# A change to a kernel

A Trainium2 kernel in raw Bass. Each change is traced through the code before it is run; then its result is given, and at the end why.

## The inputs

The reference program's inputs, by name, type and shape:

~~~text
x: float32 [6250, 32]
src: int32 [200000]
dst: int32 [200000]
edge_attr_3: float32 [200000, 3]
edge_attr_32: float32 [200000, 32]
L0_gnn_W: float32 [512, 32]
L0_gnn_b: float32 [32]
L1_gnn_w: float32 [4, 32, 32]
L1_gnn_fc_w: float32 [1, 64]
L1_gnn_fc_b: float32 [1]
L1_gnn_bias: float32 [32]
L2_gnn_W1a: float32 [32, 128]
L2_gnn_b1a: float32 [128]
L2_gnn_W2a: float32 [128, 32]
L2_gnn_b2a: float32 [32]
L2_gnn_W1b: float32 [32, 128]
L2_gnn_b1b: float32 [128]
L2_gnn_W2b: float32 [128, 32]
L2_gnn_b2b: float32 [32]
L3_gnn_lin0_w: float32 [32, 32]
L3_gnn_lin0_b: float32 [32]
L3_gnn_en1_w: float32 [128, 32]
L3_gnn_en1_b: float32 [128]
L3_gnn_en2_w: float32 [1024, 128]
L3_gnn_en2_b: float32 [1024]
L3_gnn_conv_bias: float32 [32]
L3_gnn_gru_wih: float32 [96, 32]
L3_gnn_gru_whh: float32 [96, 32]
L3_gnn_gru_bih: float32 [96]
L3_gnn_gru_bhh: float32 [96]
~~~

## The kernel

This version passes the check below. Parts that the changes do not touch are left out, as marked.

~~~python
import concourse.bass as bass
from concourse import mybir
from contextlib import ExitStack
F32 = mybir.dt.float32
I32 = mybir.dt.int32
ALU = mybir.AluOpType
ACT = mybir.ActivationFunctionType
AXX = mybir.AxisListType.X
P = 128
D = 32
ROW = 40
W_SRC, W_DST, W_SLO, W_DLO, W_A3, W_A32 = 0, 1, 2, 3, 4, 7
NY = 16
HEADS = 4
EH = 128
STEPS = 6
U = 4
Q = 4
# ... lines 19 to 21 left out
    def __init__(self, engine, sem, base=0):
        self.engine, self.sem, self.base, self.n = engine, sem, base, 0
# ... lines 24 to 35 left out
    k.NP = k.NB * P
# ... lines 37 to 44 left out
    k.NT = (need + body - 1) // body * body
    k.TURNS = k.NT // body
    k.BC = (k.NT + P - 1) // P
    return k
def semaphores(k, ctx, prefix=""):
# ... lines 50 to 54 left out
def rows_of(ap, p=P):
    return ap.rearrange("(b p) f -> p b f", p=p)
def spread(vector, parts=P):
    return vector.rearrange("(a f) -> a f", a=1).to_broadcast([parts, vector.shape[0]])
# ... lines 59 to 62 left out
        last = k.nc.tensor.matmul(flat[:, b * 512:(b + 1) * 512], k.zeros[:, 0:P], k.zeros[:, :],
                                  start=True, stop=True)
    last.then_inc(done, 1)
def layernorm_relu(k, step, x, h, big, small, squares_summed, scaled):
    v = k.nc.vector
    wide = [P, k.NB, D]
# ... lines 69 to 84 left out
        sb = lambda n, s, d=F32: ctx.enter_context(nc.sbuf_tensor(n, s, d))
        sem = semaphores(k, ctx)
# ... lines 87 to 102 left out
        block = ctx.enter_context(nc.Block())
# ... lines 104 to 136 left out
        def _(act):
            layernorm_root(k, act, small, squares_summed, scaled)
            act.wait_ge(pad_made, 3)
            n = Q * Q
            for s in range(2):
                view = k.edges[s].rearrange("(p c t) w -> p c (t w)", p=P, c=n)
                for c in range(n):
                    act.dma_start(view[:, c, :], pad[:, :, :].rearrange("p t w -> p (t w)")).then_inc(padded, 16)
            act.wait_ge(padded, 2 * n * 16)
# ... lines 146 to 161 left out
        def _(pe):
            pe.wait_ge(consts, 5)
            pe.wait_ge(loaded, 16 * n_loads[0])
            flip = nc.tensor.transpose
            for c in range(8):
                flip(tp[:, c // 4, c % 4 * P:c % 4 * P + P], en2_rows[:, c, :], k.ident[:, :])
            flip(tp[0:D, 2, 0:EH], en1_rows[:, :], k.ident[:, :])
            for s in range(2):
                flip(tp[0:D, 2, P + s * 96:P + s * 96 + 96], gru_rows[:, s, :], k.ident[0:96, 0:96])
            flip(tp[0:D, 3, 0:D], lin_rows[:, :], k.ident[0:D, 0:D]).then_inc(turned, 1)
# ... lines 172 to 194 left out
def place_edges(k, a):
    nc = k.nc
    T1 = k.TC + 1
    with ExitStack() as ctx:
        sb = lambda n, s, d=F32: ctx.enter_context(nc.sbuf_tensor(n, s, d))
        sem = semaphores(k, ctx)
# ... lines 201 to 209 left out
        last = sb("last", [P, 2, k.NB])
# ... lines 211 to 218 left out
        block = ctx.enter_context(nc.Block())
        @block.sync
        def _(sp):
            sp.wait_ge(cleared, 1)
            for s, name in enumerate(("src", "dst")):
                sp.dma_start(keys[:, s, 0:k.TC], a[name][0:k.TC * P].rearrange("(p t) -> p t", p=P)).then_inc(loaded, 16)
                sp.dma_start(keys[0:k.REM, s, k.TC:T1], column(a[name][k.TC * P:k.E])).then_inc(loaded, 16)
            sp.wait_ge(table, 1)
            with nc.allow_non_contiguous_dma(reason="a small table is turned"):
                sp.dma_start(k.block_dram[:, :].rearrange("s (c p) -> p s c", p=P), of_tile_i[:, :, :]).then_inc(tabled, 16)
            sp.wait_ge(tabled, 16)
            sp.dma_start(k.tile_block[0:1, :, U:U + k.BC * P], k.block_dram.rearrange("(a s) t -> a s t", a=1)).then_inc(tabled, 16)
            sp.wait_ge(tabled, 32)
        @block.gpsimd
        def _(pool):
            step = Steps(pool, numbered)
            step(nc.gpsimd.iota(tile_no[:, :], [[P, k.BC]], base=0, channel_multiplier=1,
                                allow_small_or_imprecise_dtypes=True))
        @block.tensor
        def _(pe):
            pe.wait_ge(counted, 1)
            for s in range(2):
                nc.tensor.matmul(sums[:, s, 0, 0:k.NB], k.ones[:, :], count[:, s, :], start=True, stop=True)
                done = nc.tensor.matmul(sums[:, s, 1, 0:k.NB], k.below[:, :], count[:, s, :], start=True, stop=True)
            done.then_inc(summed, 1)
        @block.vector
        def _(dve):
# ... lines 246 to 265 left out
            for s in range(2):
# ... lines 267 to 274 left out
                wide = [P, k.BC, k.NB]
# ... lines 276 to 298 left out
def sort_edges(k, a):
    nc = k.nc
    C = 11
    turns = k.TC // (2 * C)
    assert turns * 2 * C == k.TC
    with ExitStack() as ctx:
        sb = lambda n, s, d=F32: ctx.enter_context(nc.sbuf_tensor(n, s, d))
        sem = semaphores(k, ctx)
        attr3 = sb("attr3", [P, k.TC + 1, 3])
        rows = [sb(f"rows{h}", [P, C, ROW]) for h in range(2)]
        to = [sb(f"to{h}", [P, 2, C], I32) for h in range(2)]
        loaded = sem("attr3_in")
        attr_in = [sem(f"attr32_in{h}") for h in range(2)]
        packed, free, put, cleared = sem("packed"), sem("rows_free"), sem("placed"), sem("rows_cleared")
        sent = k.sent
        started = sem("scatter_started")
        block = ctx.enter_context(nc.Block())
# ... lines 316 to 318 left out
        def _(sp):
            sp.dma_start(attr3[:, 0:k.TC, :], a["edge_attr_3"][0:k.TC * P, :].rearrange("(p t) f -> p t f", p=P)).then_inc(loaded, 16)
            sp.dma_start(attr3[0:k.REM, k.TC, :], a["edge_attr_3"][k.TC * P:k.E, :]).then_inc(loaded, 16)
            sp.wait_ge(cleared, 2)
            with sp.Fori(0, turns) as i:
                for h in range(2):
                    sp.wait_ge(free, 2 * i + h + 1)
                    sp.dma_start(rows[h][:, :, W_A32:W_A32 + D],
                                 main[:, bass.ds(i * (2 * C) + h * C, C), :]).then_inc(attr_in[h], 16)
            sp.wait_ge(free, 2 * turns + 1)
            sp.dma_start(rows[0][0:k.REM, 0, W_A32:W_A32 + D], a["edge_attr_32"][k.TC * P:k.E, :]).then_inc(attr_in[0], 16)
# ... lines 330 to 365 left out
        def _(act):
            act.sem_inc(free, 2)
            with act.Fori(0, turns) as i:
                for h in range(2):
                    act.wait_ge(sent[h], EACH * i + EACH)
                    act.sem_inc(free, 1)
def read_sorted(k):
    nc = k.nc
    C = k.NT // Q // Q
    with ExitStack() as ctx:
        sb = lambda n, s, d=F32: ctx.enter_context(nc.sbuf_tensor(n, s, d))
        sem = semaphores(k, ctx)
# ... lines 378 to 385 left out
        used, steps, made, stored = sem("sorted_used"), sem("read_steps"), sem("harm_made"), sem("harm_stored")
# ... lines 387 to 389 left out
        block = ctx.enter_context(nc.Block())
        @block.sync
        def _(sp):
            with sp.Fori(0, n // 2) as i:
                for h in range(2):
                    sp.wait_ge(used, 2 * i + h + 1)
                    for s in range(2):
                        sp.dma_start(rows[s][h][:, :, :], view[s][:, bass.ds((2 * i + h) * C, C), :]).then_inc(rows_in[h], 16)
        @block.scalar
        def _(act):
            with act.Fori(0, n // 2) as i:
                for h in range(2):
                    act.wait_ge(squared, 2 * i + h + 1)
                    nc.scalar.activation(t[:, :, 0], t[:, :, 0], ACT.Sqrt).then_inc(rooted, 1)
                    act.wait_ge(made, 2 * i + h + 1)
                    act.dma_start(k.harm_dram.rearrange("p (t j) -> p t j", j=NY)[:, bass.ds((2 * i + h) * C, C), :],
                                  harm[h][:, :, :]).then_inc(stored, 16)
                    act.wait_ge(stored, (2 * i + h + 3) * 16)
# ... lines 408 to 466 left out
def project_nodes(k, name, src, rhs, width, sinks, sink, finish=None, store=None):
    nc, G = k.nc, k.G
    with ExitStack() as ctx:
        sb = lambda n, s, d=F32: ctx.enter_context(nc.sbuf_tensor(f"{name}_{n}", s, d))
        pb = lambda n, s: ctx.enter_context(nc.psum_tensor(f"{name}_{n}", s, F32))
        sem = semaphores(k, ctx, f"{name}_")
        group, flat = sb("group", [P, G, D]), sb("flat", [D, G * P])
        turned_ps, product = pb("turned_ps", [D, 1024]), pb("product", [P, 512])
        copied, turned, flattened = sem("copied"), sem("turned"), sem("flattened")
        multiplied, sunk, steps, stored = sem("multiplied"), sem("sunk"), sem("steps"), sem("stored")
        block = ctx.enter_context(nc.Block())
        @block.gpsimd
        def _(pool):
            with pool.Fori(0, k.NG) as g:
                pool.wait_ge(turned, g + 1)
                nc.gpsimd.tensor_copy(group[:, :, :], src[:, bass.ds(g * G, G), :]).then_inc(copied, 1)
        @block.tensor
        def _(pe):
            pe.sem_inc(turned, 1)
            with pe.Fori(0, k.NG) as g:
                pe.wait_ge(copied, g + 1)
                for j in range(G):
                    last = nc.tensor.transpose(turned_ps[:, j * P:(j + 1) * P], group[:, j, :], k.ident[:, :])
                last.then_inc(turned, 1)
                pe.wait_ge(flattened, g + 1)
                pe.wait_ge(sunk, g + 1)
                for j in range(G):
                    last = nc.tensor.matmul(product[:, j * width:(j + 1) * width], flat[:, j * P:(j + 1) * P],
                                            rhs, start=True, stop=True)
                last.then_inc(multiplied, 1)
        @block.scalar
        def _(act):
            act.sem_inc(multiplied, 1)
            with act.Fori(0, k.NG) as g:
                act.wait_ge(turned, g + 2)
                act.wait_ge(multiplied, g + 1)
                nc.scalar.activation(flat[:, :], turned_ps[:, 0:G * P], ACT.Copy).then_inc(flattened, 1)
        @block.vector
        def _(dve):
            step = Steps(dve, steps)
            dve.sem_inc(sunk, 1)
            taken = product[:, 0:G * width].rearrange("p (j w) -> p j w", w=width)
# ... lines 509 to 519 left out
        def _(sp):
            if store:
                sp.wait_ge(stored, 1)
                for to, what in store:
                    sp.dma_start(rows_of(to), what).then_inc(stored, 16)
                sp.wait_ge(stored, 1 + 16 * len(store))
def harmonic_table(k):
    nc, G = k.nc, k.G
    with ExitStack() as ctx:
        sb = lambda n, s, d=F32: ctx.enter_context(nc.sbuf_tensor(n, s, d))
        sem = semaphores(k, ctx)
        group, flat, wide = sb("t0_group", [P, G, D]), sb("t0_flat", [D, G * P]), sb("t0_wide", [P, 2, G, NY * D])
        turned_ps = ctx.enter_context(nc.psum_tensor("t0_turned", [D, 1024], F32))
        product = ctx.enter_context(nc.psum_tensor("t0_product", [P, 6, 512], F32))
        copied, turned, flattened = sem("t0_copied"), sem("t0_turned_s"), sem("t0_flattened")
        multiplied, taken, stored = sem("t0_multiplied"), sem("t0_taken"), sem("t0_stored")
        out = rows_of(k.harm_table)
        block = ctx.enter_context(nc.Block())
        @block.gpsimd
        def _(pool):
            with pool.Fori(0, k.NG) as g:
                pool.wait_ge(turned, g + 1)
                nc.gpsimd.tensor_copy(group[:, :, :], k.H[:, bass.ds(g * G, G), :]).then_inc(copied, 1)
        @block.tensor
        def _(pe):
            pe.sem_inc(turned, 1)
            pe.sem_inc(taken, 6)
            with pe.Fori(0, k.NG) as g:
                pe.wait_ge(copied, g + 1)
# ... lines 549 to 552 left out
                for j in range(G):
                    pe.wait_ge(taken, g * G + j + (6 if j == 0 else 1))
# ... lines 555 to 557 left out
        def _(act):
            with act.Fori(0, k.NG) as g:
                act.wait_ge(turned, g + 2)
                act.wait_ge(taken, g * G + 6)
                nc.scalar.activation(flat[:, :], turned_ps[:, 0:G * P], ACT.Copy).then_inc(flattened, 1)
        @block.vector
        def _(dve):
            dve.sem_inc(stored, 16)
            for g in range(k.NG):
                if g >= 1:
                    dve.wait_ge(stored, g * 16)
                for j in range(G):
                    dve.wait_ge(multiplied, g * G + j + 1)
                    nc.vector.tensor_copy(wide[:, g % 2, j, :], product[:, j % 6, :]).then_inc(taken, 1)
        @block.sync
        def _(sp):
            for g in range(k.NG):
                sp.wait_ge(taken, 6 + (g + 1) * G)
                sp.dma_start(out[:, g * G:(g + 1) * G, :], wide[:, g % 2, :, :]).then_inc(stored, 16)
                sp.wait_ge(stored, 16 * (g + 2))
def gather(k, pool, s, c, q, free, copied, started, index, table, into, landed, before=0):
    g = k.nc.gpsimd
    pool.wait_ge(free, c + (before + 1))
    g.tensor_copy(index[q][:, :], k.other[s][:, bass.ds(c * U, U)]).then_inc(copied, 1)
    pool.wait_ge(copied, c + (before + 1))
    pool.sem_inc(started, 1)
    for u in range(U):
        g.indirect_dma_start(into[q][:, u, :], None, table,
                             bass.IndirectOffsetOnAxis(ap=index[q][:, u:u + 1], axis=0)).then_inc(landed[q], 16)
def one_hot_away(k, s, c, hot, near):
    for u in range(U):
        last = k.nc.scalar.activation(hot[:, u, :], k.iota[:, :], ACT.Abs, bias=k.neglo[s][:, bass.ds(c * U + u, 1)])
    last.then_inc(near, 1)
# ... lines 591 to 595 left out
def harmonic_layer(k):
    nc, s = k.nc, 1
    with ExitStack() as ctx:
        sb = lambda n, sh, d=F32: ctx.enter_context(nc.sbuf_tensor(n, sh, d))
        pb = lambda n, sh: ctx.enter_context(nc.psum_tensor(n, sh, F32))
        sem = semaphores(k, ctx)
        index = [sb(f"h_index{q}", [P, U], I32) for q in range(Q)]
        got = [sb(f"h_got{q}", [P, U, NY * D]) for q in range(Q)]
        harm = [sb(f"h_harm{q}", [P, U, NY]) for q in range(Q)]
        attr = [sb(f"h_attr{q}", [P, U, D]) for q in range(Q)]
        hot = [sb(f"h_hot{q}", [P, U, P]) for q in range(Q)]
# ... lines 607 to 614 left out
        free, copied, started = sem("h_free"), sem("h_copied"), sem("h_started")
        landed, base = k.landed, k.landed_base
        loaded = [sem(f"h_loaded{q}") for q in range(Q)]
        stored = [sem(f"h_stored{q}") for q in range(Q)]
        near, made, flipped, flat = sem("h_near"), sem("h_made"), sem("h_flipped"), sem("h_flat")
# ... lines 620 to 622 left out
        block = ctx.enter_context(nc.Block())
        @block.sync
        def _(sp):
            with sp.Fori(0, k.TURNS) as i:
                for q in range(Q):
                    c = i * Q + q
                    sp.wait_ge(free, c + 1)
                    sp.dma_start(harm[q][:, :, :], k.harm_dram.rearrange("p (t j) -> p t j", j=NY)[:, bass.ds(c * U, U), :]).then_inc(loaded[q], 16)
                    sp.dma_start(attr[q][:, :, :], rows[:, bass.ds(c * U, U), W_A32:W_A32 + D]).then_inc(loaded[q], 16)
        @block.gpsimd
        def _(pool):
            with pool.Fori(0, k.TURNS) as i:
                for q in range(Q):
                    gather(k, pool, s, i * Q + q, q, free, copied, started, index, k.harm_table, got, landed)
        @block.scalar
        def _(act):
            for q in range(Q):
                act.sem_inc(stored[q], 16)
            with act.Fori(0, k.TURNS) as i:
                for q in range(Q):
# ... lines 643 to 646 left out
                    nc.scalar.activation(turned[q % 2][:, :], turned_ps[q % 2][:, :], ACT.Copy).then_inc(flat, 1)
                    act.wait_ge(near, c + 1)
                    one_hot_of(k, hot[q]).then_inc(made, 1)
                    act.wait_ge(hidden_done, c + 1)
                    act.wait_ge(stored[q], 16 * i + 16)
                    nc.scalar.activation(hidden[q][:, :], hidden_ps[q % 2][:, :], ACT.Relu, bias=k.en1_b[:, 0:1]).then_inc(hidden_made, 1)
                    act.wait_ge(hidden_made, c + 1)
                    act.dma_start(k.hid_dram[:, bass.ds(c * (U * P), U * P)], hidden[q][:, :]).then_inc(stored[q], 16)
            for q in range(Q):
                act.wait_ge(stored[q], 16 * (k.TURNS + 1))
            layernorm_root(k, act, small, squares_summed, scaled)
        @block.tensor
        def _(pe):
            pe.sem_inc(free, Q)
            zero_psum(k, sums, 4, steps)
            with pe.Fori(0, k.TURNS) as i:
                for q in range(Q):
# ... lines 664 to 671 left out
                    pe.wait_ge(made, c + 1)
# ... lines 673 to 678 left out
        def _(dve):
            v = nc.vector
            dve.sem_inc(msg_made, 2)
            with dve.Fori(0, k.TURNS) as i:
                for q in range(Q):
                    c = i * Q + q
                    dve.wait_ge(msg_made, c + 1)
                    dve.wait_ge(landed[q], i * (16 * U) + (base + 16 * U))
# ... lines 687 to 693 left out
                    v.tensor_reduce(msg[q][:, :, :].rearrange("p u o -> p (u o)"),
                                    product[q % 2][:, :, :].rearrange("p u (o j) -> p (u o) j", j=NY), AXX, ALU.add).then_inc(msg_made, 1)
# ... lines 696 to 700 left out
    k.landed_base += 1 * k.TURNS * 16 * U
def attention_tables(k):
    nc = k.nc
    with ExitStack() as ctx:
        sb = lambda n, s, d=F32: ctx.enter_context(nc.sbuf_tensor(n, s, d))
        sem = semaphores(k, ctx)
        least = sb("at_least", [P, 2])
        table = sb("at_table", [P, k.NB, D + HEADS])
        moved = sb("at_moved", [P, k.NB, HEADS])
        row = sb("at_row", [1, 2])
        ps = ctx.enter_context(nc.psum_tensor("at_ps", [P, 512], F32))
        steps, ready, turned, reduced, spread_s, stored = (sem(f"at_{n}") for n in ("steps", "ready", "turned", "reduced", "spread", "stored"))
        half = k.scores[:, :, HEADS:2 * HEADS]
        block = ctx.enter_context(nc.Block())
        @block.vector
        def _(dve):
            v = nc.vector
            step = Steps(dve, steps)
            step(v.tensor_copy(table[:, :, 0:D], k.H[:, :, :]))
            step(v.tensor_copy(table[:, :, D:D + HEADS], half))
            step(v.tensor_copy(moved[:, :, :], half))
            v.tensor_reduce(least[:, 0:1], moved[:, :, :].rearrange("p b h -> p (b h)"), AXX, ALU.min).then_inc(ready, 1)
            dve.wait_ge(turned, 1)
# ... lines 724 to 730 stand in the diff
        def _(pe):
            pe.wait_ge(ready, 1)
            nc.tensor.transpose(ps[0:1, 0:P], least[:, 0:1], k.ident[:, :]).then_inc(turned, 1)
            pe.wait_ge(reduced, 1)
            nc.tensor.matmul(ps[:, 256:257], k.ones[0:1, :], row[0:1, 0:1], start=True, stop=True).then_inc(spread_s, 1)
# ... lines 736 to 766 stand in the diff
                    act.wait_ge(free, c + 1)
                    one_hot_away(k, s, c, hot[q], near)
                    act.wait_ge(near, c + 1)
                    one_hot_of(k, hot[q]).then_inc(made, 1)
        @block.tensor
        def _(pe):
            pe.sem_inc(free, Q)
            with pe.Fori(0, k.TURNS) as i:
# ... lines 775 to 814 stand in the diff
    nc = k.nc
    with ExitStack() as ctx:
        steps = semaphores(k, ctx)("own_steps")
        own_t = ctx.enter_context(nc.sbuf_tensor("own_t", [P, k.NB, HEADS], F32))
        block = ctx.enter_context(nc.Block())
        @block.vector
        def _(dve):
            v = nc.vector
            step = Steps(dve, steps)
            wide = [P, k.NB, HEADS]
            step(v.tensor_scalar(k.own[:, :, 0:HEADS], k.scores[:, :, 0:HEADS], k.fcb[:, 0:1], None, ALU.add))
            step(v.tensor_scalar(own_t[:, :, :], k.most[:, :, :], k.least[:, 0:1], None, ALU.subtract))
            step(v.tensor_tensor(own_t[:, :, :], own_t[:, :, :], k.own[:, :, 0:HEADS], ALU.add))
            step(v.scalar_tensor_tensor(k.own[:, :, HEADS:2 * HEADS], own_t[:, :, :], 0.2, own_t[:, :, :], ALU.mult, ALU.max))
            step(v.memset(k.pooled[:, :, :], 0.0))
def attention_layer(k):
    nc, s, W = k.nc, 0, HEADS * D + HEADS
    with ExitStack() as ctx:
# ... lines 833 to 839 stand in the diff
        score = sb("a_score", [P, 2, U, HEADS])
        load = [sb(f"a_load{q}", [P, U, W]) for q in range(Q)]
# ... lines 842 to 859 stand in the diff
                act.wait_ge(scored, i * Q + (q + 1))
                nc.scalar.activation(load[q % Q][:, :, HEADS * D:W], score[:, q % 2, :, :], ACT.Exp).then_inc(powered, 1)
            def turn(i, first=False):
                for q in range(Q):
                    c = i * Q + q
                    act.wait_ge(free, c + 1)
                    one_hot_away(k, s, c, hot[q], near)
                    act.wait_ge(near, c + 1)
                    one_hot_of(k, hot[q]).then_inc(made, 1)
                    act.wait_ge(turned, c + 1)
                    nc.scalar.activation(cold[q % 2][:, :, :].rearrange("p u e -> p (u e)"), turned_ps[q % 2][:, :], ACT.Copy).then_inc(flat, 1)
                    if q >= 1 or not first:
                        power(i, q - 1)
            turn(0, first=True)
# ... lines 874 to 877 left out
        def _(pe):
            def sum_up(i, q):
                pe.wait_ge(loaded, i * Q + (q + 1))
                pe.wait_ge(added, i * Q + (q + 1))
                for u in range(U):
                    last = nc.tensor.matmul(sums[q % 2][:, u, 0:W], hot[q % Q][:, u, :], load[q % Q][:, u, :], start=True, stop=True)
                last.then_inc(free, 1)
            def turn(i, first=False):
                for q in range(Q):
                    c = i * Q + q
                    pe.wait_ge(made, c + 1)
                    for u in range(U):
                        last = nc.tensor.transpose(turned_ps[q % 2][:, u * P:(u + 1) * P], hot[q][:, u, :], k.ident[:, :])
# ... lines 891 to 893 left out
                    for u in range(U):
                        last = nc.tensor.matmul(own_ps[q % 2][:, u * 2 * HEADS:(u + 1) * 2 * HEADS], cold[q % 2][:, u, :],
                                                k.own[:, bass.ds(at[u], 1), :].rearrange("p a h -> p (a h)"), start=True, stop=True)
                    last.then_inc(owned, 1)
                    if q >= 1 or not first:
                        sum_up(i, q - 1)
            pe.sem_inc(free, Q)
            pe.sem_inc(added, 2)
            turn(0, first=True)
            with pe.Fori(1, k.TURNS) as i:
                turn(i)
            sum_up(k.TURNS - 1, Q - 1)
        @block.vector
        def _(dve):
            v = nc.vector
# ... lines 909 to 915 stand in the diff
                step(v.tensor_tensor(z, got[q][:, :, D:D + HEADS], own[:, :, 0, :], ALU.add))
                step(v.scalar_tensor_tensor(z, z, 0.2, z, ALU.mult, ALU.max))
                step(v.tensor_tensor(z, z, own[:, :, 1, :], ALU.subtract))
                step(v.tensor_scalar(z, z, 0.0, None, ALU.min))
                dve.sem_inc(scored, 1)
            def weigh(i, q):
                dve.wait_ge(powered, i * Q + (q + 1))
                p, f = load[q % Q], got[q % Q]
                for u in range(U):
                    wide = [P, HEADS, D]
                    last = v.tensor_tensor(p[:, u, 0:HEADS * D].rearrange("p (h f) -> p h f", h=HEADS),
                                           f[:, u, 0:D].unsqueeze(1).to_broadcast(wide),
                                           p[:, u, HEADS * D:W].unsqueeze(2).to_broadcast(wide), ALU.mult)
                last.then_inc(loaded, 1)
            def add(i, q):
# ... lines 931 to 934 left out
                for u in range(U):
                    to = k.pooled[:, bass.ds(at[u], 1), :].rearrange("p a w -> p (a w)")
                    step(v.tensor_tensor(to, to, sums[q % 2][:, u, 0:W], ALU.add))
                dve.sem_inc(added, 1)
            def turn(i, first=False):
                for q in range(Q):
                    rate(i, q)
                    if q >= 1 or not first:
                        weigh(i, q - 1)
                    if q >= 2 or not first:
                        add(i, q - 2)
            turn(0, first=True)
            with dve.Fori(1, k.TURNS) as i:
                turn(i)
# ... lines 949 to 955 stand in the diff
        sb = lambda n, s, d=F32: ctx.enter_context(nc.sbuf_tensor(n, s, d))
        sem = semaphores(k, ctx)
        share = sb("o_share", [P, k.NB, HEADS])
        group, flat = sb("o_group", [P, G, P]), sb("o_flat", [P, G * P])
        big, small = sb("ln_big2", [P, k.NB, D]), sb("ln_small2", [P, 2, k.NB])
        turned_ps = ctx.enter_context(nc.psum_tensor("o_turned", [P, 1024], F32))
        product = ctx.enter_context(nc.psum_tensor("o_product", [P, 512], F32))
# ... lines 963 to 965 left out
        block = ctx.enter_context(nc.Block())
        @block.vector
        def _(dve):
            v = nc.vector
            step = Steps(dve, steps)
            step(v.tensor_scalar(share[:, :, :], k.pooled[:, :, HEADS * D:HEADS * D + HEADS], 1e-30, float(HEADS), ALU.max, ALU.mult))
            step(v.reciprocal(share[:, :, :], share[:, :, :]))
            with dve.Fori(0, k.NG) as g:
                turn = step.turn(g, K)
                for j in range(G):
                    wide = [P, HEADS, D]
                    turn(v.tensor_tensor(group[:, j, :].rearrange("p (h f) -> p h f", h=HEADS),
                                         k.pooled[:, bass.ds(g * G + j, 1), 0:HEADS * D].rearrange("p a (h f) -> p (a h) f", h=HEADS),
                                         share[:, bass.ds(g * G + j, 1), :].rearrange("p a h -> p (a h)").unsqueeze(2).to_broadcast(wide), ALU.mult))
# ... lines 980 to 988 left out
        def _(pe):
            with pe.Fori(0, k.NG) as g:
                pe.wait_ge(ready, g + 1)
                for j in range(G):
                    last = nc.tensor.transpose(turned_ps[:, j * P:(j + 1) * P], group[:, j, :], k.ident[:, :])
                last.then_inc(turned, 1)
                pe.wait_ge(flattened, g + 1)
                for j in range(G):
                    last = nc.tensor.matmul(product[:, j * D:(j + 1) * D], flat[:, j * P:(j + 1) * P], k.w1[:, :], start=True, stop=True)
                last.then_inc(multiplied, 1)
        @block.scalar
        def _(act):
            with act.Fori(0, k.NG) as g:
                act.wait_ge(turned, g + 1)
                nc.scalar.activation(flat[:, :], turned_ps[:, 0:G * P], ACT.Copy).then_inc(flattened, 1)
            layernorm_root(k, act, small, squares_summed, scaled)
def node_networks(k):
    nc, G = k.nc, k.G
    half = G * P // 2
    with ExitStack() as ctx:
        sb = lambda n, s, d=F32: ctx.enter_context(nc.sbuf_tensor(n, s, d))
        sem = semaphores(k, ctx)
# ... lines 1011 to 1016 left out
        copied, turned, flattened, first_done, first_made, second_done, steps, stored = (
            sem(f"n_{n}") for n in ("copied", "turned_s", "flattened", "first_done", "first_made", "second_done", "steps", "stored"))
        block = ctx.enter_context(nc.Block())
        @block.gpsimd
        def _(pool):
            with pool.Fori(0, k.NG) as g:
                pool.wait_ge(turned, g + 1)
                nc.gpsimd.tensor_copy(group[:, :, :], k.H[:, bass.ds(g * G, G), :]).then_inc(copied, 1)
        @block.tensor
        def _(pe):
            pe.sem_inc(turned, 1)
            pe.sem_inc(steps, 2)
            with pe.Fori(0, k.NG) as g:
                pe.wait_ge(copied, g + 1)
# ... lines 1031 to 1047 left out
        def _(act):
            with act.Fori(0, k.NG) as g:
                act.wait_ge(turned, g + 2)
                nc.scalar.activation(flat[:, :], turned_ps[:, 0:G * P], ACT.Copy).then_inc(flattened, 1)
                act.wait_ge(first_done, g + 1)
                for n in range(2):
                    last = nc.scalar.activation(inner[:, n, :].rearrange("p (m e) -> p m e", m=2), inner_ps[:, n, :, 0:half],
                                                ACT.Relu, bias=k.b2in[:, n:n + 1])
                last.then_inc(first_made, 1)
        @block.vector
        def _(dve):
            with dve.Fori(0, k.NG) as g:
                dve.wait_ge(second_done, g + 1)
                for n, to in enumerate((k.first, second)):
                    nc.vector.tensor_tensor(to[:, bass.ds(g * G, G), :], outer_ps[:, n, 0:G * D].rearrange("p (j f) -> p j f", f=D),
                                            k.b2out[:, n, :].unsqueeze(1).to_broadcast([P, G, D]), ALU.add).then_inc(steps, 1)
        @block.sync
        def _(sp):
            sp.wait_ge(steps, 2 * k.NG + 2)
            sp.dma_start(rows_of(k.second_table), second[:, :, :]).then_inc(stored, 16)
            sp.wait_ge(stored, 16)
def gating_layer(k):
    nc, W = k.nc, 2 * D
    HALF = U // 2
    with ExitStack() as ctx:
        sb = lambda n, sh, d=F32: ctx.enter_context(nc.sbuf_tensor(n, sh, d))
        pb = lambda n, sh: ctx.enter_context(nc.psum_tensor(n, sh, F32))
        sem = semaphores(k, ctx)
        index = [sb(f"g_index{q}", [P, U], I32) for q in range(Q)]
        got = [sb(f"g_got{q}", [P, U, D]) for q in range(Q)]
        attr = [sb(f"g_attr{q}", [P, U, D]) for q in range(Q)]
        hot = [sb(f"g_hot{q}", [P, U, P]) for q in range(Q)]
# ... lines 1080 to 1087 left out
        free, copied, started = sem("g_free"), sem("g_copied"), sem("g_started")
        landed, base = k.landed, k.landed_base
        loaded = [sem(f"g_loaded{q}") for q in range(Q)]
        fetched = [sem(f"g_fetched{q}") for q in range(Q)]
        stored = [sem(f"g_stored{q}") for q in range(Q)]
        near, made, squashed, gated_s, steps = (sem(f"g_{n}") for n in ("near", "made", "squashed", "gated_s", "steps"))
# ... lines 1094 to 1096 left out
        block = ctx.enter_context(nc.Block())
        @block.sync
        def _(sp):
            def put(s, i, q):
                sp.wait_ge(biased, (i * Q + q) * HALF + (s * chunks + 2) * HALF)
                sp.dma_start(k.weight_dram[q][:, bass.ds(i * (U * D * D) + s * (HALF * D * D), HALF * D * D)],
                             weight[q][:, :, :].rearrange("p u w -> p (u w)")).then_inc(stored[q], 16)
            for s in range(2):
                rows = k.edges[s].rearrange("(p t) w -> p t w", p=P)
                first = s * chunks
                def turn(i, opening=False):
                    for q in range(Q):
                        c = i * Q + q
                        sp.wait_ge(free, c + (first + 1))
                        sp.dma_start(attr[q][:, :, :], rows[:, bass.ds(c * U, U), W_A32:W_A32 + D]).then_inc(loaded[q], 16)
                        sp.dma_start(hidden[q][:, :], k.hid_dram[:, bass.ds(c * (U * P) + s * (HALF * P), HALF * P)]).then_inc(fetched[q], 16)
# ... lines 1113 to 1121 left out
            for q in range(Q):
                sp.wait_ge(stored[q], 16 * (2 * k.TURNS + 1))
        @block.gpsimd
        def _(pool):
            for s in range(2):
                with pool.Fori(0, k.TURNS) as i:
                    for q in range(Q):
                        gather(k, pool, s, i * Q + q, q, free, copied, started, index, k.second_table, got, landed, s * chunks)
# ... lines 1130 to 1144 left out
        def _(pe):
            pe.sem_inc(free, Q)
            for s in range(2):
                first = s * chunks
# ... lines 1149 to 1166 left out
        def _(dve):
            v = nc.vector
            def add(s, i, q):
# ... lines 1170 to 1173 left out
                for u in range(U):
                    to = total[:, bass.ds(at[u], 1), :].rearrange("p a w -> p (a w)")
# ... lines 1176 to 1212 left out
def edge_conditioned_layer(k, out):
# ... lines 1214 to 1219 left out
    with ExitStack() as ctx:
        sb = lambda n, sh, d=F32: ctx.enter_context(nc.sbuf_tensor(n, sh, d))
        sem = semaphores(k, ctx)
        index = [sb(f"e_index{h}", [P, 2 * U], I32) for h in range(2)]
        got = [sb(f"e_got{q}", [P, U, D]) for q in range(Q)]
        weight = [sb(f"e_weight{q}", [P, U, WIDE]) for q in range(Q)]
        hot = [sb(f"e_hot{q}", [P, U, P]) for q in range(Q)]
# ... lines 1227 to 1231 left out
        landed, base = k.landed_last, 0
        loaded = [sem(f"e_loaded{q}") for q in range(Q)]
        copied, started = sem("e_copied"), sem("e_started")
        near, made, scaled_a, scaled_b, msg_made, reached, folded, free = (
            sem(f"e_{n}") for n in ("near", "made", "scaled_a", "scaled_b", "msg_made", "reached", "folded", "free"))
# ... lines 1237 to 1242 left out
        block = ctx.enter_context(nc.Block())
        n_out = out.shape[0]
        @block.sync
        def _(sp):
            with sp.Fori(0, STEPS) as r:
                with sp.Fori(0, k.TURNS) as i:
                    for q in range(Q):
# ... lines 1250 to 1252 left out
                        sp.dma_start(weight[q][:, :, :].rearrange("p u w -> p (u w)"),
                                     k.weight_dram[q][:, bass.ds(i * (U * WIDE), U * WIDE)]).then_inc(loaded[q], 16)
            sp.wait_ge(cleared, 1)
            sp.dma_start(rows_of(out[0:(k.NB - 1) * P, :]), k.X[:, 0:k.NB - 1, :]).then_inc(t_stored, 16)
# ... lines 1257 to 1259 left out
        def _(pool):
            g_ = nc.gpsimd
            def fill(h, t):
                g_.tensor_copy(index[h][:, :], k.other[s][:, bass.ds(t, 2 * U)]).then_inc(copied, 1)
            def turn(r, i, opening=False):
                for q in range(Q):
# ... lines 1266 to 1268 left out
                    pool.wait_ge(copied, r * (2 * k.TURNS + 1) + i * 2 + (q // 2 + 1))
                    pool.sem_inc(started, 1)
                    for u in range(U):
                        at = q % 2 * U + u
                        g_.indirect_dma_start(got[q][:, u, :], None, k.round_table,
                                              bass.IndirectOffsetOnAxis(ap=index[q // 2][:, at:at + 1], axis=0)).then_inc(landed[q], 16)
                    if q == 0:
                        if opening:
                            pool.wait_ge(scaled_b, r * chunks + Q)
                        else:
                            for other in (2, 3):
                                pool.wait_ge(landed[other], done)
                        pool.sem_inc(passed, 1)
                        fill(1, i * (Q * U) + 2 * U)
                    if q == 2:
                        for other in (0, 1):
                            pool.wait_ge(landed[other], done + 16 * U)
                        pool.sem_inc(passed, 1)
                        fill(0, i * (Q * U) + Q * U)
            with pool.Fori(0, STEPS) as r:
# ... lines 1289 to 1295 left out
                pool.wait_ge(copied, (r + 1) * (2 * k.TURNS + 1))
        @block.scalar
        def _(act):
            a_ = nc.scalar
            act.dma_start(rows_of(k.round_table), k.H[:, :, :]).then_inc(t_stored, 16)
            with act.Fori(0, STEPS) as r:
                with act.Fori(0, k.TURNS) as i:
                    for q in range(Q):
# ... lines 1304 to 1306 left out
                        act.wait_ge(near, r * chunks + c + 1)
                        one_hot_of(k, hot[q]).then_inc(made, 1)
                with act.Fori(0, k.NG) as g:
                    n = r * k.NG + g
                    act.wait_ge(r_turned, n + 1)
                    a_.activation(both_flat[:, :], node_ps[0][0:W, 0:G * P], ACT.Copy).then_inc(r_flat, 1)
# ... lines 1313 to 1317 left out
                act.dma_start(rows_of(k.round_table), k.H[:, :, :]).then_inc(t_stored, 16)
        @block.tensor
        def _(pe):
            t_ = nc.tensor
            def gather_up(r, i, q):
                n = r * chunks + i * Q + q
                pe.wait_ge(made, n + 1)
# ... lines 1325 to 1371 left out
        def _(dve):
            v = nc.vector
            def scale(q, a, b, done):
                w = weight[q][:, a:b, :].rearrange("p u (i o) -> p (u i) o", o=D)
                x = got[q][:, a:b, :].rearrange("p u i -> p (u i)").unsqueeze(2).to_broadcast([P, (b - a) * D, D])
                v.tensor_tensor(w, w, x, ALU.mult).then_inc(done, 1)
            def fold(r, i, q):
                n = r * chunks + i * Q + q
                dve.wait_ge(reached, n + (Q + 1))
                v.tensor_reduce(msg[q][:, 0:V, :], node_ps[q % 2][:, 0:V * FOLD].rearrange("p (u i o) -> p u o i", u=V, o=D),
                                AXX, ALU.add).then_inc(folded, 1)
            def turn(r, i, opening=False):
                for q in range(Q):
                    n = r * chunks + i * Q + q
                    dve.wait_ge(loaded[q], (r * k.TURNS + i) * 16 + 16)
                    dve.wait_ge(landed[q], (r * k.TURNS + i) * (16 * U) + (base + 16 * U))
# ... lines 1388 to 1395 left out
                    v.tensor_reduce(msg[q][:, V, :], weight[q][:, V, :].rearrange("p (i o) -> p o i", o=D), AXX, ALU.add).then_inc(msg_made, 1)
# ... lines 1397 to 1400 left out
            with dve.Fori(0, STEPS) as r:
# ... lines 1402 to 1407 left out
                with dve.Fori(0, k.NG) as g:
# ... lines 1409 to 1411 left out
                    wide = [P, G, D]
                    z = both[:, :, 0:D]
                    total = sums[:, bass.ds(g * (G * D), G * D)].rearrange("p (j f) -> p j f", f=D)
                    step(v.tensor_tensor(z, total, k.conv_b[:, :].unsqueeze(1).to_broadcast(wide), ALU.add))
# ... lines 1416 to 1418 left out
                    v.tensor_tensor(gates[:, :, :], node_ps[1][:, 0:G * P].rearrange("p (j f) -> p j f", f=P),
                                    k.gate_b[:, :].unsqueeze(1).to_broadcast([P, G, P]), ALU.add).then_inc(r_gated, 1)
                    dve.wait_ge(r_squashed, n + 1)
                    reset, update = gates[:, :, 0:D], gates[:, :, D:2 * D]
                    step(v.tensor_tensor(fresh[:, :, :], reset, gates[:, :, 3 * D:4 * D], ALU.mult))
# ... lines 1424 to 1427 left out
                    step(v.tensor_tensor(z, z, update, ALU.mult))
                    step(v.tensor_tensor(k.H[:, at, :], z, fresh[:, :, :], ALU.add))
                    assert step.n == RK
            v.tensor_tensor(k.X[:, :, :], k.X[:, :, :], k.H[:, :, :], ALU.add).then_inc(cleared, 1)
def build(nc, a, out):
    k = shapes(a["x"].shape[0], a["src"].shape[0])
    k.nc = nc
    dram = lambda n, s, d=F32: nc.dram_tensor(n, s, d).ap()
    k.edges = [dram(f"edges_by_{n}", [P * k.NT, ROW]) for n in ("src", "dst")]
# ... lines 1437 to 1444 stand in the diff
    k.hid_dram = dram("edge_hidden", [EH, k.NT * P])
    with ExitStack() as ctx:
        sb = lambda n, s, d=F32: ctx.enter_context(nc.sbuf_tensor(n, s, d))
        k.X = sb("X", [P, k.NB, D])
        k.H = sb("H", [P, k.NB, D])
        k.iota, k.ident, k.ones, k.below = (sb(n, [P, P]) for n in ("iota", "ident", "ones", "below"))
        k.zeros = sb("zeros", [P, 512])
# ... lines 1452 to 1458 left out
        k.tile_block = sb("tile_block", [1, 2, U + k.BC * P], I32)
        k.landed = [ctx.enter_context(nc.semaphore(f"landed{q}")) for q in range(Q)]
        k.landed_last = [ctx.enter_context(nc.semaphore(f"landed_last{q}")) for q in range(Q)]
        k.sent = [ctx.enter_context(nc.semaphore(f"sent{h}")) for h in range(2)]
        k.landed_base = 0
        load_and_prepare(k, a)
        k.other = [sb(f"other{s}", [P, k.NT + 2 * U], I32) for s in range(2)]
        k.neglo = [sb(f"neglo{s}", [P, k.NT]) for s in range(2)]
# ... lines 1467 to 1474 left out
        with ExitStack() as inner:
            k.scores, k.most, k.own, k.pooled = (
                inner.enter_context(nc.sbuf_tensor(n, [P, k.NB, w], F32))
                for n, w in (("scores", 2 * HEADS), ("most", HEADS), ("own", 2 * HEADS), ("pooled", HEADS * D + HEADS)))
            k.least = inner.enter_context(nc.sbuf_tensor("least", [P, 1], F32))
# ... lines 1480 to 1486 left out
        with ExitStack() as inner:
            k.first = inner.enter_context(nc.sbuf_tensor("first", [P, k.NB, D], F32))
# ... lines 1489 to 1506 left out
~~~

## The check

Each version is built for the chip and then run in the instruction-level simulator with its race detector on. The run must end, and the outputs must be finite and agree with the reference within bounds. A version can fail by a data race, a semaphore race, a deadlock, NaN or inf, wrong values, a read of memory that it has not written, or a refusal by the build. The simulator fills memory that was never written with NaN and refuses most reads of bytes that still belong to an earlier tile.

## Change 1, to the kernel above

~~~diff
--- before.py
+++ after.py
@@ -724,7 +724,6 @@
             v.tensor_reduce(row[:, 0:1], ps[0:1, 0:P], AXX, ALU.min).then_inc(reduced, 1)
             dve.wait_ge(spread_s, 1)
             step(v.tensor_scalar(k.least[:, 0:1], ps[:, 256:257], -1.0, 1.0, ALU.mult, ALU.add))
-            step(v.tensor_scalar(moved[:, :, :], moved[:, :, :], k.least[:, 0:1], None, ALU.add))
             step(v.memset(k.most[:, :, :], 0.0))
             dve.sem_inc(ready, 1)
         @block.tensor
@@ -736,31 +735,50 @@
         @block.sync
         def _(sp):
             sp.wait_ge(ready, 2)
-            sp.dma_start(rows_of(k.far_table), moved[:, :, :]).then_inc(stored, 16)
             sp.dma_start(rows_of(k.near_table), table[:, :, :]).then_inc(stored, 16)
-            sp.wait_ge(stored, 32)
+            sp.wait_ge(stored, 16)
 def attention_maxima(k):
     nc, s = k.nc, 0
+    HALF, PAIRS, F = U // 2, 2, D + HEADS
     with ExitStack() as ctx:
         sb = lambda n, sh, d=F32: ctx.enter_context(nc.sbuf_tensor(n, sh, d))
+        pb = lambda n, sh: ctx.enter_context(nc.psum_tensor(n, sh, F32))
         sem = semaphores(k, ctx)
         index = [sb(f"m_index{q}", [P, U], I32) for q in range(Q)]
-        got = [sb(f"m_got{q}", [P, U, HEADS]) for q in range(Q)]
+        got = [sb(f"m_got{q}", [P, U, F]) for q in range(Q)]
         hot = [sb(f"m_hot{q}", [P, U, P]) for q in range(Q)]
-        diag = [sb(f"m_diag{h}", [P, U, HEADS, P]) for h in range(2)]
+        diag = [sb(f"m_diag{h}", [P, HALF, HEADS, P]) for h in range(4)]
+        moved = sb("m_moved", [P, 2, U, HEADS])
         best = [sb(f"m_best{h}", [P, U * HEADS]) for h in range(2)]
-        spread_ps = [ctx.enter_context(nc.psum_tensor(f"m_spread{h}", [P, U, HEADS * P], F32)) for h in range(2)]
-        free, copied, started = sem("m_free"), sem("m_copied"), sem("m_started")
+        spread_ps = [pb(f"m_spread{h}", [P, HALF, HEADS * P]) for h in range(2)]
+        ident_ps = pb("m_ident", [P, 512])
+        free, copied, started, ident_made = sem("m_free"), sem("m_copied"), sem("m_started"), sem("m_ident_made")
         landed, base = k.landed, k.landed_base
-        near, made, diag_made, spread_s, taken, kept = (sem(f"m_{n}") for n in ("near", "made", "diag_made", "spread", "taken", "kept"))
+        stored = [sem(f"m_stored{q}") for q in range(Q)]
+        near, made, shifted, diag_made, spread_s, taken, kept = (sem(f"m_{n}") for n in ("near", "made", "shifted", "diag_made", "spread", "taken", "kept"))
         block = ctx.enter_context(nc.Block())
+        @block.sync
+        def _(sp):
+            with sp.Fori(0, k.TURNS) as i:
+                for q in range(Q):
+                    c = i * Q + q
+                    sp.wait_ge(landed[q], i * (16 * U) + (base + 16 * U))
+                    sp.dma_start(k.near_rows[:, bass.ds(c * (U * F), U * F)],
+                                 got[q][:, :, :].rearrange("p u f -> p (u f)")).then_inc(stored[q], 16)
+            for q in range(Q):
+                sp.wait_ge(stored[q], 16 * (k.TURNS + 1))
         @block.gpsimd
         def _(pool):
+            for q in range(Q):
+                pool.sem_inc(stored[q], 16)
             with pool.Fori(0, k.TURNS) as i:
                 for q in range(Q):
-                    gather(k, pool, s, i * Q + q, q, free, copied, started, index, k.far_table, got, landed)
+                    pool.wait_ge(stored[q], 16 * i + 16)
+                    pool.sem_inc(started, 1)
+                    gather(k, pool, s, i * Q + q, q, free, copied, started, index, k.near_table, got, landed)
         @block.scalar
         def _(act):
+            nc.scalar.activation(ident_ps[:, 0:P], k.ident[:, :], ACT.Copy).then_inc(ident_made, 1)
             with act.Fori(0, k.TURNS) as i:
                 for q in range(Q):
                     c = i * Q + q
@@ -775,40 +793,58 @@
                 for q in range(Q):
                     c = i * Q + q
                     pe.wait_ge(made, c + 1)
-                    pe.wait_ge(diag_made, c + 1)
-                    pe.wait_ge(taken, c + 1)
-                    for u in range(U):
-                        last = nc.tensor.matmul(spread_ps[q % 2][:, u, :], hot[q][:, u, :],
-                                                diag[q % 2][:, u, :, :].rearrange("p h e -> p (h e)"), start=True, stop=True)
-                    last.then_inc(free, 1)
+                    for h in range(PAIRS):
+                        pe.wait_ge(diag_made, c * PAIRS + (h + 1))
+                        pe.wait_ge(taken, c * PAIRS + (h + 1))
+                        for u in range(HALF):
+                            last = nc.tensor.matmul(spread_ps[h][:, u, :], hot[q][:, h * HALF + u, :],
+                                                    diag[q % 2 * PAIRS + h][:, u, :, :].rearrange("p h e -> p (h e)"), start=True, stop=True)
+                        last.then_inc(spread_s, 1)
+                    pe.sem_inc(free, 1)
         @block.vector
         def _(dve):
             v = nc.vector
+            wide = [P, HALF * HEADS, P]
+            def shift(i, q):
+                v.tensor_scalar(moved[:, q % 2, :, :], got[q][:, :, D:F], k.least[:, 0:1], None, ALU.add).then_inc(shifted, 1)
+            def spread(i, q, h):
+                dve.wait_ge(shifted, i * Q + (q + 1))
+                v.tensor_tensor(diag[q % 2 * PAIRS + h][:, :, :, :].rearrange("p u h e -> p (u h) e"),
+                                ident_ps[:, 0:P].unsqueeze(1).to_broadcast(wide),
+                                moved[:, q % 2, h * HALF:(h + 1) * HALF, :].rearrange("p u h -> p (u h)").unsqueeze(2).to_broadcast(wide),
+                                ALU.mult).then_inc(diag_made, 1)
+            def take(i, q, h):
+                c = i * Q + q
+                dve.wait_ge(spread_s, c * PAIRS + (h + 1))
+                v.tensor_reduce(best[q % 2][:, h * HALF * HEADS:(h + 1) * HALF * HEADS],
+                                spread_ps[h][:, :, :].rearrange("p u (h e) -> p (u h) e", h=HEADS), AXX, ALU.max).then_inc(taken, 1)
             def keep(i, q):
-                c, half = i * Q + q, q % 2
-                dve.wait_ge(free, c + 1 + Q)
-                v.tensor_reduce(best[half][:, :], spread_ps[half][:, :, :].rearrange("p u (h e) -> p (u h) e", h=HEADS),
-                                AXX, ALU.max).then_inc(taken, 1)
+                c = i * Q + q
                 at = blocks_of(k, dve, s, c)
-                dve.wait_ge(taken, c + 3)
+                dve.wait_ge(taken, c * PAIRS + 2 * PAIRS)
                 for u in range(U):
                     to = k.most[:, bass.ds(at[u], 1), :].rearrange("p a h -> p (a h)")
-                    v.tensor_tensor(to, to, best[half][:, u * HEADS:(u + 1) * HEADS], ALU.max).then_inc(kept, 1)
+                    v.tensor_tensor(to, to, best[q % 2][:, u * HEADS:(u + 1) * HEADS], ALU.max).then_inc(kept, 1)
                     dve.wait_ge(kept, c * U + (u + 1))
             def turn(i, first=False):
                 for q in range(Q):
+                    before = (i, q - 1) if q >= 1 else (i - 1, Q - 1)
+                    some = q >= 1 or not first
                     dve.wait_ge(landed[q], i * (16 * U) + (base + 16 * U))
-                    wide = [P, U * HEADS, P]
-                    v.tensor_tensor(diag[q % 2][:, :, :, :].rearrange("p u h e -> p (u h) e"),
-                                    k.ident[:, :].unsqueeze(1).to_broadcast(wide),
-                                    got[q][:, :, :].rearrange("p u h -> p (u h)").unsqueeze(2).to_broadcast(wide),
-                                    ALU.mult).then_inc(diag_made, 1)
-                    if q >= 1 or not first:
-                        keep(i, q - 1)
-            dve.sem_inc(taken, 2)
+                    shift(i, q)
+                    for h in range(PAIRS):
+                        if some:
+                            take(*before, h)
+                        spread(i, q, h)
+                    if some:
+                        keep(*before)
+            dve.sem_inc(taken, PAIRS)
+            dve.wait_ge(ident_made, 1)
             turn(0, first=True)
             with dve.Fori(1, k.TURNS) as i:
                 turn(i)
+            for h in range(PAIRS):
+                take(k.TURNS - 1, Q - 1, h)
             keep(k.TURNS - 1, Q - 1)
     k.landed_base += 1 * k.TURNS * 16 * U
 def attention_scores(k):
@@ -833,7 +869,6 @@
         sb = lambda n, sh, d=F32: ctx.enter_context(nc.sbuf_tensor(n, sh, d))
         pb = lambda n, sh: ctx.enter_context(nc.psum_tensor(n, sh, F32))
         sem = semaphores(k, ctx)
-        index = [sb(f"a_index{q}", [P, U], I32) for q in range(Q)]
         got = [sb(f"a_got{q}", [P, U, D + HEADS]) for q in range(Q)]
         hot = [sb(f"a_hot{q}", [P, U, P]) for q in range(Q)]
         cold = [sb(f"a_cold{h}", [P, U, P]) for h in range(2)]
@@ -842,18 +877,21 @@
         turned_ps = [pb(f"a_turned_ps{h}", [P, U * P]) for h in range(2)]
         own_ps = [pb(f"a_own_ps{h}", [P, 512]) for h in range(2)]
         sums = [pb(f"a_sums{h}", [P, U, 256]) for h in range(2)]
-        free, copied, started = sem("a_free"), sem("a_copied"), sem("a_started")
-        landed, base = k.landed, k.landed_base
+        free = sem("a_free")
+        fetched = [sem(f"a_fetched{q}") for q in range(Q)]
         near, made, turned, flat, owned, steps, summed = (
             sem(f"a_{n}") for n in ("near", "made", "turned", "flat", "owned", "steps", "summed"))
         scored, powered, loaded, added = (sem(f"a_{n}") for n in ("scored", "powered", "loaded", "added"))
         K = 4
         block = ctx.enter_context(nc.Block())
-        @block.gpsimd
-        def _(pool):
-            with pool.Fori(0, k.TURNS) as i:
-                for q in range(Q):
-                    gather(k, pool, s, i * Q + q, q, free, copied, started, index, k.near_table, got, landed)
+        @block.sync
+        def _(sp):
+            with sp.Fori(0, k.TURNS) as i:
+                for q in range(Q):
+                    c = i * Q + q
+                    sp.wait_ge(free, c + 1)
+                    sp.dma_start(got[q][:, :, :].rearrange("p u f -> p (u f)"),
+                                 k.near_rows[:, bass.ds(c * (U * (D + HEADS)), U * (D + HEADS))]).then_inc(fetched[q], 16)
         @block.scalar
         def _(act):
             def power(i, q):
@@ -909,7 +947,7 @@
             def rate(i, q):
                 c = i * Q + q
                 step = Steps(dve, steps, c * K)
-                dve.wait_ge(landed[q], i * (16 * U) + (base + 16 * U))
+                dve.wait_ge(fetched[q], 16 * i + 16)
                 dve.wait_ge(owned, c + 1)
                 own = own_ps[q % 2][:, 0:U * 2 * HEADS].rearrange("p (u t h) -> p u t h", t=2, h=HEADS)
                 z = score[:, q % 2, :, :]
@@ -949,7 +987,6 @@
             weigh(k.TURNS - 1, Q - 1)
             add(k.TURNS - 1, Q - 2)
             add(k.TURNS - 1, Q - 1)
-    k.landed_base += 1 * k.TURNS * 16 * U
 def attention_output(k):
     nc, G = k.nc, k.G
     with ExitStack() as ctx:
@@ -1437,8 +1474,8 @@
     k.harm_dram = dram("harmonics", [P, k.NT * NY])
     k.block_dram = dram("tile_blocks", [2, k.BC * P], I32)
     k.harm_table = dram("harmonic_table", [k.NP, NY * D])
-    k.far_table = dram("far_table", [k.NP, HEADS])
     k.near_table = dram("near_table", [k.NP, D + HEADS])
+    k.near_rows = dram("near_rows", [P, k.NT * (D + HEADS)])
     k.second_table = dram("second_table", [k.NP, D])
     k.round_table = dram("round_table", [k.NP, D])
     k.weight_dram = [dram(f"edge_weights{q}", [P, k.NT // Q * D * D]) for q in range(Q)]
~~~

### Trace

1. The diff, in order.
- `attention_tables`: the shift of `moved` goes; the `far_table` store goes; the `stored` wait falls from 32 to 16.
- `attention_maxima`, storage: `got` widens to F=36, `diag` becomes four half-chunk buffers, and `moved` [P,2,U,HEADS] is new. `spread_ps` is 2 x 2 banks, `ident_ps` is 1 bank. New semaphores are `ident_made`, `stored[q]` and `shifted`.
- `attention_maxima`, engines: sync stores `got` to `near_rows`; Pool waits on `stored[q]` and gathers `near_table`; ACT copies the identity to PSUM; PE works in two halves and raises `free` by `pe.sem_inc`; DVE gets `shift`, `spread`, `take` and `keep`.
- `attention_layer`: `index`, the Pool block and `landed` go; sync loads `near_rows`, signalled on `fetched[q]`; the `landed_base` increment goes.
- `build`: `far_table` out, `near_rows` [P, NT*36] in.

2. `attention_tables`. `moved` is still filled by `step(v.tensor_copy(moved...` and reduced. `table` holds the unshifted half in columns D:D+HEADS. One DMA of 16 matches `wait_ge(stored, 16)`, and `ready` still reaches 2. The new `shift` adds `k.least` to `got[..., D:F]`, which is the value `far_table` carried. Closed.

3. PSUM and legality. The banks are 2*2 + 1 = 5, where two 4-bank tensors (8) stood before. Each matmul writes 512 fp32, one bank: `spread_ps[h][:, u, :]`. `spread` takes one PSUM input (`ident_ps`) and one SBUF input, which the Trainium skill allows VectorE. ACT writes `ident_ps` in fp32, and DVE waits `ident_made, 1` before its first read. No other engine touches that bank afterwards. In SBUF, `diag` stays at 16 KiB (4 x 4096 bytes), `got` grows from 256 to 2304 bytes and `moved` adds 128, so growth is about 2 KiB; the total cannot be formed from the printed lines.

4. `got` and its store. Can Pool overwrite `got[q]` while the sync DMA reads it? Pool seeds `stored[q]` with 16. On trip i it waits 16*i+16: 16 at i=0, its own seed; 32 at i=1, which needs store 0 complete; at the last trip, store TURNS-2. Only one store per q is in flight, since sync waits `landed[q]`, which needs the next gather. The final waits are 16*(TURNS+1). DVE's read of `got` is ordered too: `free` for chunk c is raised after PE passes `diag_made`, hence after `shifted`. The extra `started` increment has no printed waiter. Closed by `pool.wait_ge(stored[q], 16 * i + 16)`.

5. `landed` waits. Both sync and DVE wait base+64 at i=0. The next 64 cannot arrive before sync's store finishes and DVE has made `diag`. The base after maxima is harmonic's plus TURNS*64. `attention_layer` no longer raises `landed`, so dropping its base increment agrees with what gating reads.

6. DVE and PE halves by hand. `taken` starts at 2.
- c=0: `spread` raises `diag_made` to 1 and 2. PE passes `diag_made` 1, `taken` 1, then 2, 2; `spread_s` becomes 1, 2.
- c=1: `shift`, `take(0,0)` at `spread_s` 1 (`taken` 3), `spread(1,0)` (`diag_made` 3), `take(0,1)` (`taken` 4), `spread(1,1)` (`diag_made` 4). `keep` of chunk 0 waits `taken` 4. PE for c=1 waits `diag_made` 3, `taken` 3, then 4, 4.
- c=4 (i=1, q=0): `before` is (0,3), so `take` waits 7 and 8, and `keep` waits `taken` 10 = 2+8.
- Last: `take(k.TURNS - 1, Q - 1, h)` waits 2*chunks-1 and 2*chunks.
No cycle appears.

7. Reuse of `diag` and `moved`. `spread` of c rewrites the buffer of c-2; `take` of c-2 in trip c-1 waited for `spread_s` from those matmuls. `moved[q % 2]` was read by the spreads of c-2, whose `diag_made` precedes that same `spread_s`. `best[q % 2]` is consumed by `keep`, with a wait on `kept` after each step. Closed.

8. `hot[q]`. What holds ACT from rewriting it? ACT waits `act.wait_ge(free, c + 1)`, then `one_hot_away` writes `hot[q]`. `free` starts at Q=4, so ACT at c=4 needs 5, PE's first increment. That increment used to be `last.then_inc(free, 1)`, attached to the final matmul reading `hot[0]`. Now the final matmul carries `last.then_inc(spread_s, 1)`, and `free` comes from the bare `pe.sem_inc(free, 1)` after it, with no `pe.wait_ge(spread_s, ...)` between.
The PSUM page of the Trainium skill states that a semaphore increment in a trailing sequencer instruction can fire while the matmul is in flight, because the sequencer waits for dispatch only; in-order MATMUL completion does not cover it.

9. Is there another path ordering ACT after those matmuls? PE's own waits before the increment at c=0 are `made` 1, `diag_made` 2 and `taken` 2; none follows from the h=1 matmuls of c=0. ACT's other waits are on `near` and `made`, its own. ACT never waits on `spread_s` or `taken`. PE's `sem_inc` for c=0 depends on nothing that follows completion of `hot[0][:, 2:4, :]` being read. So ACT's write of `hot[0]` for c=4 is unordered with the h=1 matmuls of c=0. The other printed `sem_inc` calls that release data, such as `act.sem_inc(free, 1)`, stand after a wait, for example `act.wait_ge(sent[h], ...)`; the body of `Steps` is left out. ACT can run four chunks ahead, so it may well stand at the `free` wait when the increment fires.

10. Does `free` endanger anything else? `index[q]` and `got[q]` are released by landed gathers and `shifted`, both behind `diag_made`, which PE waits for before the increment. Only `hot` is exposed.

11. `attention_layer`. Sync loads `got[q]` after `free` c+1; `free` there is still attached to the last matmul of `sum_up`, behind `loaded`, hence behind `weigh`'s reads. `fetched[q]` is 16*i+16 with one DMA in flight per q. `near_rows` columns c*144 to c*144+144 are written in maxima, whose sync block waits for all stores. Shapes agree. Closed.

12. Weighing. Values, counts, banks and the DRAM hand-over hold. The one fault found is the write of `hot[q]` by ACT against the second-half matmuls, released by an increment that does not mark completion. A race detector that follows semaphores should report it at c=4. The doubt left is whether the simulator treats PE's bare increment as following the matmuls before it. The forecast is a data race on `hot`.

Verdict before the run: it fails with a data race (chance of passing: 35 in 100).

### Result

The version failed with a data race.

~~~text
RaceCondition: Single-core race (core 0)
WRITE(m_hot0) without proper synchronization with prior op READ(m_hot0) which is PE instruction #3855, but this WRITE is only synchronized with PE instructions through #3854.
Prior Instruction I-2780 :  PE Matmult wait:S[m_taken]>=R[PE_tmp_2776] out=[dt.float32@m_spread0_set:[[1024, 128], [1, 512]]] in=[dt.float32@m_diag0_set:[[1024, 128], [1, 512]], dt.float32@m_hot0_set:[[512, 128], [1, 128]]] start_tensor_calc=True stop_tensor_calc=True tile_size=(128, 128) tile_position=(0, 0) 
Current Instruction I-2636 : ACT Activation out=[dt.float32@m_hot0_set:[[512, 128], [1, 128]]] in=[dt.float32@iota_set:[[128, 128], [1, 128]], dt.float32@neglo0_set:R[Activation_tmp_2634][[1616, 128], [1, 1]], 1, 0] func=ActivationFunctionType.Abs 
~~~

## Trying a fix

Step 8 found it. The ACT `Activation` I-2636 writes `m_hot0`, synchronized through PE #3854 only. The read, #3855, is I-2780; `m_diag0` and `m_spread0` place it in the first half, so both halves are exposed. PE must wait for both `spread_s` completions before raising `free`.

~~~diff
--- before.py
+++ after.py
@@ -801,4 +801,5 @@
                                                     diag[q % 2 * PAIRS + h][:, u, :, :].rearrange("p h e -> p (h e)"), start=True, stop=True)
                         last.then_inc(spread_s, 1)
+                    pe.wait_ge(spread_s, c * PAIRS + PAIRS)
                     pe.sem_inc(free, 1)
         @block.vector
~~~

At chunk c the halves have raised `spread_s` to 2c+2, the value PE now awaits, so `free` follows every read of `hot[q]`. The wait needs only PE's own issued matmuls, so it adds no cycle, and it adds no memory. Later `spread_s` increments follow it on PE. The remaining risk is a fault hidden behind this one, in the `stored` hand-over or in `attention_layer`; the printed counts there agree. Chance of passing: 87 in 100.

The patched version passed the check.

The pass confirms that, for the checker, ordering `free` behind both `spread_s` increments closes the race; the patched version was not run on a chip. The patch cures the fault. "PE must wait" is too strong: ACT could wait on `spread_s` itself. It gives up some queueing: the first-half matmuls of the next chunk are no longer issued before the second half of this one completes.

## Why change 1 failed

The deciding rule is in the PSUM page of the Trainium skill: a sequencer-only increment waits for dispatch, not completion. Before the change, `last.then_inc(free, 1)` sat on the last matmul reading `hot[q]`, and MATMULs complete in order, so `free` covered them all. Semaphore operations are of that class, so on a chip ACT could overwrite `hot` under a matmul still reading it; this was not run on a chip.

The trace in hindsight. Steps 8 and 9 decided it. Step 9 is false in "ACT's other waits are on `near` and `made`, its own": the printed ACT code waits on `free` and `near` and only increments `made`. Step 9 confines the exposure to the "h=1 matmuls of c=0", and step 12 repeats "against the second-half matmuls"; the message names a first-half matmul, which is equally unordered. Step 12's "should report it at c=4" stays unconfirmed: no chunk is printed. Step 9's remark on the other `sem_inc` calls rests in part on the left-out `Steps`; its argument about `hot` does not. The failing run settles step 12's doubt: the checker does not count the bare increment as completion of the matmul. The patched version passes with that increment kept, behind a wait on `spread_s`.

To carry over. When a change moves a buffer-release increment from the matmul that reads the buffer to a bare `sem_inc` after it, check whether the releasing engine, before that increment, or the overwriting engine, before its write, waits on an increment that comes, directly or through another engine, after the last of those matmuls has completed, for every half of the chunk.
